# A change to a kernel

A Trainium2 kernel in raw Bass. Each change is traced through the code before it is run; then its result is given, and at the end why.

## The inputs

The reference program's inputs, by name, type and shape:

~~~text
x: float32 [8, 256, 1024]
ctx_4096: float32 [8, 256, 1024]
pos_BxS2: int32 [8, 256]
mask_BxSxS2_ik0: int32 [8, 256, 256]
L0_xattn_Wq: float32 [1024, 4096]
L0_xattn_Wk: float32 [1024, 1024]
L0_xattn_Wv: float32 [1024, 1024]
L0_xattn_Wo: float32 [4096, 1024]
L0_ffn_qweight: int32 [128, 1024]
L0_ffn_qzeros: int32 [8, 128]
L0_ffn_scales: float32 [8, 1024]
L0_ffn_bias: float32 [1024]
~~~

## The kernel

This version passes the check below. Parts that the changes do not touch are left out, as marked.

~~~python
from contextlib import ExitStack
import numpy as np
import concourse.bass as bass
from concourse import mybir
ALU = mybir.AluOpType
ACT = mybir.ActivationFunctionType
F32 = mybir.dt.float32
F32R = mybir.dt.float32r
I32 = mybir.dt.int32
U8 = mybir.dt.uint8
AX = mybir.AxisListType
P = 128
E = 1024
KT = E // P
B, S = 8, 256
H, KVH, D = 32, 8, 128
HD2 = D // 2
HALVES = 2
HB = B // HALVES
HT = HB * S
TT = HT // P
CT = 512
NW = 512
PAIRS = H // 2
UPG = 8
UNITS_B = HALVES * HB * PAIRS
TAIL = UNITS_B - HB
MAX_POS, THETA = 1024, 10000.0
SCALE = float(np.float32(1.0) / np.sqrt(np.float32(D)))
MASKED = -1e30
EPS = 1e-5
BITS = 4
NIB = 32 // BITS
GS = 128
L_M1, L_M7, L_M5, L_M2, L_M6, A11, A22 = range(7)
M1, M7, M4, M5, M3, M2, M6 = range(7)
BK_S, BK_Q, BK_T, BK_O = (0, 4), 2, 4, 6
# ... lines 38 to 44 stand in the diff
    steps = np.arange(0, D, 2, dtype=np.float32) / np.float32(D)
    inv_freq = np.float32(1) / np.power(THETA, steps.astype(np.float64)).astype(np.float32)
    freqs = np.arange(MAX_POS, dtype=np.float32)[:, None] * inv_freq[None]
    cos = np.cos(freqs.astype(np.float64)).astype(np.float32)
    sin = np.sin(freqs.astype(np.float64)).astype(np.float32)
    return np.concatenate([cos, cos, sin, -sin], axis=1)
def build(nc, x, ctx_t, x_tiles, x_pieces, pos, mask, wq, wk, wv, wo, qweight, qzeros, scales, bias, table, ident, out):
    x_rows = x.rearrange("b s e -> (b s) e").rearrange("(r p) e -> r p e", p=P)
    o_rows = out.rearrange("b s e -> (b s) e").rearrange("(r p) e -> r p e", p=P)
    mask_rows = mask.rearrange("(h b) (q p) k -> h p b q k", p=P, b=HB)
    with ExitStack() as stack:
        def sem(name):
            return stack.enter_context(nc.semaphore(name))
        def dram(name, shape):
            return nc.dram_tensor(name, shape, F32, kind="Internal").ap()
        def sb(name, shape, dt):
            return stack.enter_context(nc.sbuf_tensor(name, shape, dt))
        identity = sb("identity", [P, P], F32)
        xring = [sb(f"xring{i}", [P, E], F32) for i in range(2)]
        wraw = [sb(f"wraw{i}", [P, E], F32) for i in range(2)]
        idx = sb("idx", [P, 2 * TT], I32)
# ... lines 66 to 73 left out
        ps = stack.enter_context(nc.psum_tensor("ps", [P, 8, NW], F32))
        with ExitStack() as early:
# ... lines 76 to 78 left out
            wq_t = sb_ab("wq_t", [P, 2, KT, 2, D], F32R)
# ... lines 80 to 82 left out
            scores = sb_ab("scores", [P, HB * 2 * NW], F32)
            probs = sb_ab("probs", [P, 2, 2, 2, S], F32)
            rope_tmp = sb_ab("rope_tmp", [P, 2, NW], F32)
# ... lines 86 to 90 left out
        with ExitStack() as late:
# ... lines 92 to 94 left out
            b_parts = sb_c("b_parts", [P, 2, 2, NW], F32R)
            dense = sb_c("dense", [P, 4, E], F32)
            rows = sb_c("rows", [P, 16, E], F32)
# ... lines 98 to 100 left out
            spare = sb_c("spare", [P, 8, NW], F32)
# ... lines 102 to 130 left out
        rope_half = [rope_tmp, s_buf[:, 0:2 * NW].rearrange("p (a n) -> p a n", a=2)]
# ... lines 132 to 136 left out
        w_raw = [b[:, :].rearrange("p (k d) -> p k d", k=KT) for b in wraw]
# ... lines 138 to 161 left out
        out_stored = sem("out_stored")
        c_hi, c_lo, wv_hi, wv_lo = sem("c_hi"), sem("c_lo"), sem("wv_hi"), sem("wv_lo")
        w_hi, w_lo = sem("w_hi"), sem("w_lo")
        kv_done, kv_hi, kv_lo = sem("kv_done"), sem("kv_hi"), sem("kv_lo")
# ... lines 166 to 172 left out
        q_done, q_rot, q_sum, q_hi, q_lo = sem("q_done"), sem("q_rot"), sem("q_sum"), sem("q_hi"), sem("q_lo")
# ... lines 174 to 186 left out
        ffn_done, ffn_added, biased = sem("ffn_done"), sem("ffn_added"), sem("biased")
# ... lines 188 to 203 left out
            return (k // 4) * 16
        def row_tile(r):
            tset, half, bb, qt = r // 8, r // 4 % 2, r // 2 % 2, r % 2
            return (half * HB + bb * 2 + tset) * 2 + qt
        M_LEFT = (L_M1, L_M7, A22, L_M5, A11, L_M2, L_M6)
        RIGHT_SUMS = {M1: ALU.add, M7: ALU.add, M4: ALU.subtract, M3: ALU.subtract, M6: ALU.add}
        EVEN, ODD = 0, 8
        M_TO = {M1: ((ODD, 1, ALU.add),),
                M7: ((EVEN, 0, ALU.add),),
                M4: ((EVEN, 0, ALU.add), (ODD, 0, ALU.add)),
                M5: ((EVEN, 0, ALU.subtract), (EVEN, 1, ALU.add)),
                M3: ((EVEN, 1, ALU.add), (ODD, 1, ALU.add)),
                M2: ((ODD, 0, ALU.add), (ODD, 1, ALU.subtract)),
                M6: ((ODD, 1, ALU.add),)}
        def spared(m):
            return len(M_TO[m]) == 2, sum(len(M_TO[i]) == 2 for i in range(m))
        def rights_in(s):
            n = s // 2 + 1
            return (n + min(n, PAIRS // 2)) * 16
        def sums_before(s):
# ... lines 224 to 229 stand in the diff
            def load_ring(item):
                if item >= 2:
                    sp.wait_ge(c_lo, item - 1)
                if C_WV1 <= item < C_H1:
                    sp.dma_start(cring_wv[item % 2], wv[1, item - C_WV1]).then_inc(c_in[item % 2], 16)
                elif item >= C_WV0:
                    sp.dma_start(cring_wv[item % 2], wv[0, item - C_WV0]).then_inc(c_in[item % 2], 16)
                else:
                    t = item if item < TT else item - C_H1 + TT
                    sp.dma_start(cring[item % 2], ctx_t[t]).then_inc(c_in[item % 2], 16)
            def load_head(i, src):
                if i >= 2:
                    sp.wait_ge(w_lo, i - 1)
                sp.dma_start(w_raw[i % 2], src).then_inc(raw_in[i % 2], 16)
            def load_rows(t):
                if t >= 2:
                    sp.wait_ge(ln_chain, 2 * t - 2)
                sp.dma_start(xring[t % 2][:, :], x_rows[t]).then_inc(x_in[t % 2], 16)
            def load_piece(i):
                if i < 2:
# ... lines 250 to 340 left out
            for s in range(4):
                sp.wait_ge(kv_stored[s], UNITS_A // 4 * 16)
# ... lines 343 to 374 left out
            def attention(G, half, first=False, last=False, switch=False):
                g, nh = (0, 1) if switch else (G - half * 8 + 1, half)
                for u8 in range(UPG):
# ... lines 378 to 387 left out
                    if b < 2 and not (last and par == 0) and not last:
                        src = wq[(2 * (p + 2) + b) % H] if switch else wq[G * 4 + (2 * par + 4 + b - 32 * half)]
                        sp.wait_ge(w_lo, G * 4 + (2 * par + b + 19))
                        sp.dma_start(w_raw[b], src).then_inc(raw_in[b], 16)
# ... lines 392 to 421 left out
            def load_step(s):
                m, p = s // PAIRS, s % PAIRS
                if s < 2:
                    sp.wait_ge(x_lo, TT)
                    sp.wait_ge(w_lo, 80)
# ... lines 427 to 437 left out
                if m == M1:
                    sp.dma_start(raw[:, 0:NW], wo[p, 0, :, 0:NW]).then_inc(right_in[s % 2], 16)
                    sp.dma_start(raw[:, NW:E], wo[p, 1, :, NW:E]).then_inc(right_in[s % 2], 16)
                elif m in (M7, M6):
                    sp.dma_start(raw[:, :], wo[p, 1 if m == M7 else 0]).then_inc(right_in[s % 2], 16)
                elif m == M4:
                    sp.dma_start(blocks, wo[p, :, :, 0:NW].rearrange("j d c -> d j c")).then_inc(right_in[s % 2], 16)
                elif m == M3:
                    sp.dma_start(blocks, wo[p, :, :, NW:E].rearrange("j d c -> d j c")).then_inc(right_in[s % 2], 16)
                elif m == M5:
                    sp.dma_start(raw[:, 0:NW], wo[p, 1, :, NW:E]).then_inc(right_in[s % 2], 16)
                else:
                    sp.dma_start(raw[:, 0:NW], wo[p, 0, :, 0:NW]).then_inc(right_in[s % 2], 16)
# ... lines 451 to 457 left out
            for s in range(4, STEPS):
                load_step(s)
                if s in (5, 7):
                    q = 62 + (s - 5) // 2
                    store_outputs(q, 31, q % 2)
                if s in (6, 9):
                    q = 62 + (s - 6) // 3
                    store_sums(q, 31, q % 2)
                if s < 20:
                    r = (s - 4 + 8) % 16
                    sp.dma_start(rows[:, r, :], x_rows[row_tile(r)]).then_inc(rows_in[r // 8], 16)
                if s == 20:
                    sp.dma_start(packed, qweight).then_inc(dense_in, 16)
                if s == 21:
                    sp.dma_start(scale_rows, scales.rearrange("r (a n) -> r a n", a=1).broadcast_to([KT, P // KT, E])
                                 ).then_inc(dense_in, 16)
                if s == 22:
                    sp.dma_start(zero_words[:, :],
                                 qzeros.rearrange("g (a w) -> g a w", a=1).broadcast_to([KT, P // KT, E // NIB])
                                 ).then_inc(dense_in, 16)
                if s == 23:
# ... lines 479 to 487 stand in the diff
            def kv_bank(k):
                if k >= 4:
                    if is_value(k - 4):
                        pe.wait_ge(kv_lo, k - 3)
                    else:
                        pe.wait_ge(k_rot, keys_before(k - 4) + 1)
                return ps[:, BK_KV[k % 4], :]
            def value_unit(k, items=None, first=False):
                t = k % TT
                bank = kv_bank(k)
                for i in range(KT):
                    if first and i % 2 == 0:
                        pe.wait_ge(wv_lo, i // 2 + 1)
                    if items is not None and i % 2 == 0:
                        pe.wait_ge(c_lo, items + i // 2 + 1)
                    mm = products(pe, bank, lambda i: [act_v[:, l, i, t * P:(t + 1) * P] for l in range(2)],
                                  lambda i: [wv_parts[:, i, l, :] for l in range(2)], [i], 0, KT - 1)
                mm.then_inc(kv_done, 1)
            def key_unit(k, head):
                c = k % 2
                if c == 0:
                    pe.wait_ge(w_lo, head + 1)
                products(pe, kv_bank(k), lambda i: [wq_t[:, head % 2, i, l, :] for l in range(2)],
# ... lines 511 to 538 left out
                if 2 <= t < 6:
                    table_fill(t + 2)
            for u in range(16):
                key_unit(K_H1 + u, KVH + u // 2)
            for t in range(TT):
                value_unit(V_H1_N0 + t, items=C_WV0 if t == 0 else None)
            def query(pair, i, part, m, pieces=None):
                j, c = i % 2, i // 2
                if part == 0:
                    if i < 2:
                        pe.wait_ge(w_lo, pair * 2 + (17 + j))
                    pe.wait_ge(q_rot, m - 1)
                for k0 in (4 * part, 4 * part + 2):
                    if pieces is not None:
                        pe.wait_ge(next_lo, pieces + k0 // 2 + 1)
                    mm = products(pe, ps[:, BK_Q + j, :], lambda k: [wq_t[:, j, k, l, :] for l in range(2)],
                                  lambda k: [act_v[:, l, k, c * CT:(c + 1) * CT] for l in range(2)],
                                  range(k0, k0 + 2), 0, KT - 1)
                if part == 1:
                    mm.then_inc(q_done, 1)
            def score(G, u8, first=False, fresh=False):
# ... lines 560 to 566 stand in the diff
                    pe.wait_ge(k_in[b], G * 16 + 16)
                if not fresh:
                    pe.wait_ge(max_done, G * 16 + (2 * u8 - 2))
                for j in range(2):
                    for qt in range(2):
                        q0 = b % 2 * S + qt * P
                        mm = products(pe, ps[:, BK_S[u8 % 2] + j, qt * S:(qt + 1) * S],
                                      lambda k: [q_parts[:, c, j, l, q0:q0 + P] for l in range(2)],
                                      lambda k: [k_parts[:, b, l, :] for l in range(2)], [0], 0, 0)
                    mm.then_inc(s_done, 1)
            def weigh(G, u8, fresh=False, tail=False):
                par, b = u8 // 4, u8 % 4
                if par == 0:
                    pe.wait_ge(v_in[b], G * 16 + 16)
                if not fresh:
                    pe.wait_ge(o_copied, G * UPG + (u8 - 1))
                if tail:
                    pe.wait_ge(tail_lo, u8 - 3)
                else:
                    pe.wait_ge(pt_lo, G * UPG + (u8 + 1))
                products(pe, ps[:, BK_O + u8 % 2, :], lambda k: [v_parts[:, b, k, l, :] for l in range(2)],
# ... lines 588 to 601 left out
                            mm = pe.transpose(bank[:, 2 * j + qt], probs[:, par, j, qt, kt * P:(kt + 1) * P], identity[:, :])
                mm.then_inc(tail_turned, 1)
            def attention(G, first=False, switch=False, last=False):
                for u8 in range(UPG):
                    i, pair = u8 % 4, G * 2 + (u8 // 4 + 1)
                    if u8 < UPG - 1:
                        score(G, u8 + 1, fresh=first and u8 == 0)
                    elif not last:
                        score(G + 1, 0)
                    if last and u8 >= 4:
                        if u8 < 6:
                            weigh(G, u8 - 2)
                        if u8 > 4:
                            weigh(G, u8 - 1, tail=True)
                        turn(u8)
                        continue
                    pieces = 2 * (u8 - 4) if switch and u8 in (4, 6) else None
                    query(pair, i, 0, G * UPG + (u8 + 4), pieces)
                    if u8 >= 2:
                        weigh(G, u8 - 2, fresh=first and u8 < 4)
                    elif not first:
# ... lines 623 to 640 stand in the diff
            attention(7, switch=True)
            with pe.Fori(8, 15) as G:
                attention(G)
            attention(15, last=True)
            def block_step(m, p, s, slot):
                pe.wait_ge(left_lo, s + 1)
                pe.wait_ge(right_lo, s + 1)
                ends = isinstance(p, int) and p == PAIRS - 1
                begins = isinstance(p, int) and p == 0
                onto = m == M7
                for i in range(8):
                    if begins:
                        if m > 0:
                            pe.wait_ge(m_out, 8 * (m - 1) + i + 1)
                        elif i == 0:
                            pe.wait_ge(max_done, 2 * UNITS_B)
                        elif i == 4:
                            weigh(15, UPG - 1, tail=True)
                        elif i == 6:
                            pe.wait_ge(o_copied, UNITS_B)
                    lh, ll = [a_parts[:, slot, l, i * P:(i + 1) * P] for l in range(2)]
# ... lines 662 to 687 left out
            def dense(r):
                pe.wait_ge(y_lo, 2 * r + 2)
                for n in range(2):
# ... lines 691 to 693 left out
                    else:
                        pe.wait_ge(ffn_added, 2 * (r - 2) + n + 1)
                    products(pe, ps[:, bank, :], lambda k: [x2t[r % 2][:, l, k, :] for l in range(2)],
                             lambda k: [w_parts[:, k, l, n * NW:(n + 1) * NW] for l in range(2)],
# ... lines 698 to 707 left out
        def _(act):
# ... lines 709 to 719 left out
            def head_hi(i, count, freed=None):
                act.wait_ge(raw_in[i % 2], count)
                if freed is not None:
                    act.wait_ge(*freed)
                act.activation(wq_t[:, i % 2, :, 0, :], w_raw[i % 2], ACT.Copy).then_inc(w_hi, 1)
# ... lines 725 to 729 left out
            def store_unit(k):
                act.wait_ge(kv_lo, k + 1)
                src = kv_out[k % 4].bitcast(F32)
                if is_value(k):
# ... lines 734 to 736 left out
                    dst = v_dram[b, :, kt, :, n * NW:(n + 1) * NW]
# ... lines 738 to 741 left out
            def key_hi(k, count):
                act.wait_ge(k_sum, count)
# ... lines 744 to 757 left out
            def split_next(i):
                act.wait_ge(q_done, 62 + 2 * (i // 4))
# ... lines 760 to 766 left out
            for t in range(TT):
                if t + 2 < TT:
                    ring_hi(t + 2)
                if t in (4, 5):
                    head_hi(t - 4, 16)
# ... lines 772 to 776 left out
            for u in range(16):
# ... lines 778 to 780 left out
                if u % 2 == 1:
                    head_hi(g + 2, (g + 2) // 2 * 16 + 16, (kv_done, K_H0 + u + 1))
# ... lines 783 to 795 left out
            for u in range(16):
# ... lines 797 to 799 left out
                if u % 2 == 1:
                    head_hi(KVH + g + 2, (KVH + g + 2) // 2 * 16 + 16, (kv_done, K_H1 + u + 1))
# ... lines 802 to 807 left out
            store_unit(UNITS_A - 1)
            def query_hi(tile, m, scored=None):
                j, c = tile
                act.wait_ge(q_sum, m + 1)
                if scored is not None:
                    act.wait_ge(s_done, scored)
                act.activation(q_parts[:, c, j, 0, :], rope_tmp[:, 0, :], ACT.Copy).then_inc(q_hi, 1)
# ... lines 815 to 844 left out
            def step_hi(s):
                if s < 2:
                    act.wait_ge(q_done, 128)
# ... lines 848 to 855 left out
                act.activation(b_parts[:, s % 2, 0, :], wraw[s % 2][:, 0:NW], ACT.Copy).then_inc(right_hi, 1)
            def attention(G, first=False, last=False, switch=False):
                for u8 in range(UPG):
                    b = u8 % 4
                    tail = last and u8 >= 4
                    if b == 0 and not tail:
                        head_hi(1, G * 32 + (u8 // 4 * 16 + 10 * 16), (q_done, G * UPG + (u8 + 4)))
                    if b == 3 and not last:
                        head_hi(0, G * 32 + (u8 // 4 * 16 + 11 * 16), (q_done, G * UPG + (u8 + 4)))
# ... lines 865 to 867 left out
                    if not (last and u8 >= 5):
                        i = (u8 + 3) % 4
                        scored = G * 16 + (2 * (u8 + 1 - i) + (0 if i < 2 else 4))
                        query_hi(TILES[i], G * UPG + (u8 + 3), None if first and u8 == 0 else scored)
                    if u8 < UPG - 1:
                        nxt, nG = u8 + 1, G
                    else:
                        nxt, nG = 0, G + 1
                    if not (last and u8 == UPG - 1):
                        if last and u8 > 4:
                            act.wait_ge(tail_turned, u8 - 4)
                        elif not (first and u8 == 0):
                            act.wait_ge(squared, G * UPG + u8)
                        exponents(nG, nxt)
                    if last and u8 <= 4 or not last:
                        if u8 > 0:
                            turned_hi(G, u8 - 1, first=first and u8 < 3)
                        elif not first:
                            turned_hi(G - 1, UPG - 1)
                    if tail:
                        tail_high(u8)
                    if last and u8 in (5, 6):
                        step_hi(u8 - 5)
                    if not (last and u8 == UPG - 1):
# ... lines 892 to 901 stand in the diff
            attention(0, first=True)
            with act.Fori(1, 7) as G:
                attention(G)
            attention(7, switch=True)
            with act.Fori(8, 15) as G:
                attention(G)
            attention(15, last=True)
            def dense_hi(i):
                if i == 0:
                    for s in range(2):
                        act.wait_ge(o_stored[s], 32 * 32)
                    act.wait_ge(sums_stored, 64 * 16)
                act.wait_ge(wf_full, i + 1)
                act.activation(w_parts[:, i, 0, :], w_full, ACT.Copy).then_inc(wf_hi, 1)
            def product_copied(m, n):
                if n > 0:
                    act.wait_ge(m_added, 8 * n)
                for i in range(8):
                    if i < 7:
                        act.wait_ge(m_done, 7 * m + i + 1)
                    else:
                        act.wait_ge(step_done, (m + 1) * PAIRS)
                    act.activation(spare[:, i, :], ps[:, i, :], ACT.Copy).then_inc(m_spared, 1)
            for s in range(2, STEPS):
                step_hi(s)
                if s % PAIRS == 0:
# ... lines 928 to 935 stand in the diff
            def dense_fill_hi(f):
                r, k = f // 2, 4 * (f % 2)
                act.wait_ge(y_done, f + 1)
                if r < 2:
                    act.wait_ge(step_done, STEPS - 1 + r)
                else:
                    act.wait_ge(ffn_done, 2 * (r - 1))
                act.activation(x2t[r % 2][:, 0, k:k + 4, :], ps[:, f % 2, :].rearrange("p (k t) -> p k t", k=4),
                               ACT.Copy).then_inc(y_hi, 1)
            for f in range(32):
                dense_fill_hi(f)
                if f == 11:
                    act.wait_ge(ln_var, 3)
                    act.activation(ln_tmp[:, 1, 8:16], ln_tmp[:, 0, 8:16], ACT.Sqrt).then_inc(ln_root, 1)
        @block.vector
        def _(dve):
            chain = [0]
            def ring_lo(item):
                dve.wait_ge(c_hi, item + 1)
                if C_WV1 <= item < C_H1 or item >= C_WV0:
                    a = item - (C_WV1 if item < C_H1 else C_WV0)
# ... lines 957 to 962 left out
                dve.tensor_tensor(dst, src, hi.bitcast(F32), ALU.subtract).then_inc(c_lo, 1)
            def head_lo(i):
                dve.wait_ge(w_hi, i + 1)
                dve.tensor_tensor(wq_t[:, i % 2, :, 1, :], w_raw[i % 2], wq_t[:, i % 2, :, 0, :].bitcast(F32),
                                  ALU.subtract).then_inc(w_lo, 1)
            def value_lo(k):
                dve.wait_ge(kv_hi, k + 1)
                dve.tensor_tensor(kv_out[k % 4][:, 1, :], ps[:, BK_KV[k % 4], :], kv_out[k % 4][:, 0, :].bitcast(F32),
                                  ALU.subtract).then_inc(kv_lo, 1)
# ... lines 972 to 983 left out
            def key_rot(k):
                dve.wait_ge(kv_done, k + 1)
                dve.wait_ge(kv_lo, k - 1)
                rotate(rope_half[k % 2], BK_KV[k % 4], k % 2, k_rot)
            def key_lo(k):
                dve.wait_ge(kv_hi, k + 1)
                dve.scalar_tensor_tensor(kv_out[k % 4][:, 1, :], rope_half[k % 2][:, 0, :], SCALE,
                                         kv_out[k % 4][:, 0, :].bitcast(F32), ALU.mult, ALU.subtract).then_inc(kv_lo, 1)
            def tile_stats(t, src):
                for n in range(2):
                    op = dve.bn_stats(stats[:, t, n, :], src[:, n * NW:(n + 1) * NW])
# ... lines 995 to 1020 left out
            def tile_lo(t):
                dve.wait_ge(x_hi, t + 1)
                dve.tensor_tensor(act_v[:, 1, :, t * P:(t + 1) * P], x_tile[t % 4],
                                  act_v[:, 0, :, t * P:(t + 1) * P].bitcast(F32), ALU.subtract).then_inc(x_lo, 1)
            def rest_of_next(i):
                dve.wait_ge(next_hi, i + 1)
                dve.tensor_tensor(next_rows(i, 1), next_raw[i % 4], next_rows(i, 0).bitcast(F32),
                                  ALU.subtract).then_inc(next_lo, 1)
# ... lines 1029 to 1033 left out
            for a in range(4):
                dve.wait_ge(wv_hi, a + 1)
                dve.tensor_tensor(wv_parts[:, 2 * a:2 * a + 2, 1, :], wv_raw[a],
                                  wv_parts[:, 2 * a:2 * a + 2, 0, :].bitcast(F32), ALU.subtract).then_inc(wv_lo, 1)
# ... lines 1038 to 1044 left out
            for t in range(TT):
                if t + 2 < TT:
                    ring_lo(t + 2)
                if t in (4, 5):
                    head_lo(t - 4)
# ... lines 1050 to 1056 left out
            for u in range(16):
# ... lines 1058 to 1063 left out
                if u % 2 == 1:
                    head_lo(u // 2 + 2)
# ... lines 1066 to 1082 left out
            for u in range(16):
# ... lines 1084 to 1086 left out
                if u % 2 == 1:
                    head_lo(KVH + u // 2 + 2)
# ... lines 1089 to 1094 left out
            def query_rot(bank, c, m, first=False):
                dve.wait_ge(q_done, m + 1)
                if not first:
                    dve.wait_ge(q_lo, m)
                rotate(rope_tmp, BK_Q + bank, c, q_rot)
            def set_mask(b, half):
                dve.tensor_scalar(mask_add[:, b, :], mask8[:, half, b, :], 0, MASKED, ALU.is_equal, ALU.mult).then_inc(mask_set, 1)
            def masked(G, u8, half, fresh=False):
                par, b = u8 % 2, u8 % 4
                if not fresh:
# ... lines 1105 to 1119 left out
            def step_lo(s):
                dve.wait_ge(left_hi, s + 1)
                dve.tensor_tensor(a_parts[:, s % 2, 1, :], xring[s % 2][:, :], a_parts[:, s % 2, 0, :].bitcast(F32),
                                   ALU.subtract).then_inc(left_lo, 1)
# ... lines 1124 to 1129 left out
            def out_copy(G, u8, fresh=False):
                par, slot = u8 % 2, u8 // 2 % 2
                dve.wait_ge(av_done, G * UPG + (u8 + 1))
                if par == 0 and not fresh:
# ... lines 1134 to 1137 left out
            def next_head_lo(j, count):
                dve.wait_ge(w_hi, count)
                dve.tensor_tensor(wq_t[:, j, :, 1, :], w_raw[j], wq_t[:, j, :, 0, :].bitcast(F32),
                                  ALU.subtract).then_inc(w_lo, 1)
            def tail_low(u8):
                for kt in range(2):
# ... lines 1144 to 1146 left out
                    op = dve.tensor_tensor(lo, ps[:, bank, :].rearrange("p (a n) -> p a n", a=4), hi.bitcast(F32), ALU.subtract)
                op.then_inc(tail_lo, 1)
            def attention(G, half, first=False, switch=False, fresh_masks=False, last=False):
                for u8 in range(UPG):
                    b = u8 % 4
                    tail = last and u8 >= 4
                    if not (last and u8 >= 5):
                        if switch and u8 in (5, 7):
                            dve.wait_ge(rope_in[(u8 - 5) // 2], 32)
                        query_rot((u8 + 3) % 2, TILES[(u8 + 3) % 4][1], G * UPG + (u8 + 3))
# ... lines 1157 to 1166 left out
                    if not (last and u8 == UPG - 1):
                        masked(nG, nxt, nh, fresh=first and u8 == 0 or last and nxt >= 6)
                    if switch and u8 in (2, 4, 5, 6):
                        rest_of_next((0, None, 3, 4, 7)[u8 - 2])
                    if b == 0 and not tail:
                        next_head_lo(1, G * 4 + (2 * (u8 // 4) + 20))
                    if b == 3 and not last:
                        next_head_lo(0, G * 4 + (2 * (u8 // 4) + 21))
# ... lines 1175 to 1177 left out
                        if u8 > 4:
                            out_copy(G, u8 - 1)
                    elif u8 >= 2:
                        out_copy(G, u8 - 2, fresh=first and u8 < 6)
                    elif not first:
                        out_copy(G - 1, UPG + u8 - 2)
                    if not (last and u8 == UPG - 1):
                        inverse_sum(nG, nxt)
                    if switch and u8 in (2, 3, 5):
                        rest_of_next((1, 2, None, 5)[u8 - 2])
                    if switch and u8 == 7:
                        set_mask(1, 1)
                    if fresh_masks and u8 < 2:
                        set_mask(2 + u8, 1)
                    if last and u8 in (6, 7):
                        step_lo(u8 - 6)
                    if tail:
                        tail_low(u8)
            dve.wait_ge(x_centred, 8)
            for b in range(HB):
                set_mask(b, 0)
# ... lines 1199 to 1206 stand in the diff
                attention(G, 0)
            attention(7, 0, switch=True)
            attention(8, 1, fresh_masks=True)
            with dve.Fori(9, 15) as G:
                attention(G, 1)
            attention(15, 1, last=True)
            out_copy(15, UPG - 1)
            def product_out(m):
                two, before = spared(m)
                for i in range(8):
                    if two:
                        dve.wait_ge(m_spared, 8 * before + i + 1)
                    elif i < 7:
                        dve.wait_ge(m_done, 7 * m + i + 1)
                    else:
                        dve.wait_ge(step_done, (m + 1) * PAIRS)
                    base, n, op = M_TO[m][0]
                    dst = rows[:, base + i, n * NW:(n + 1) * NW]
                    if op == ALU.add:
                        dve.tensor_tensor(dst, ps[:, i, :], dst, ALU.add).then_inc(m_out, 1)
                    else:
                        dve.tensor_tensor(dst, dst, ps[:, i, :], ALU.subtract).then_inc(m_out, 1)
            def product_again(m, i):
                base, n, op = M_TO[m][1]
                dst = rows[:, base + i, n * NW:(n + 1) * NW]
                dve.tensor_tensor(dst, dst, spare[:, i, :], op).then_inc(m_added, 1)
            def dense_full(i):
                if i > 0:
                    dve.wait_ge(wf_lo, i)
                dve.tensor_scalar(w_full.bitcast(I32), packed, BITS * i, 2 ** BITS - 1, ALU.logical_shift_right,
                                  ALU.bitwise_and).then_inc(dq_step, 1)
                dve.wait_ge(dq_step, 2 * i + 1)
                dve.tensor_tensor(w_full, w_full.bitcast(I32), zeros_f, ALU.subtract).then_inc(dq_step, 1)
                dve.wait_ge(dq_step, 2 * i + 2)
                dve.tensor_tensor(w_full, w_full, scale_rows, ALU.mult).then_inc(wf_full, 1)
            def dense_lo(i):
                dve.wait_ge(wf_hi, i + 1)
                dve.tensor_tensor(w_parts[:, i, 1, :], w_full, w_parts[:, i, 0, :].bitcast(F32),
                                  ALU.subtract).then_inc(wf_lo, 1)
            def y_normalize(r):
                if r >= 4:
                    dve.wait_ge(y_done, 2 * (r - 4) + 2)
                dve.tensor_scalar(xn[r % 4].rearrange("p (j r) -> p j r", j=NIB),
                                  rows[:, r, :].rearrange("p (r j) -> p j r", j=NIB),
                                  mean_var[:, r, 0:1], inv_std[:, r:r + 1], ALU.subtract, ALU.mult).then_inc(y_norm, 1)
            def row_stats(r):
                tile_stats(r, rows[:, r, :])
            for s in range(2, STEPS):
                if s % PAIRS == 1 and s > PAIRS:
                    m = s // PAIRS - 1
                    if m == M1:
                        dve.wait_ge(rows_in[1], 8 * 16)
                    if m == M7:
                        dve.wait_ge(rows_in[0], 8 * 16)
                    product_out(m)
                step_lo(s)
                if s > PAIRS and 2 <= s % PAIRS < 6:
                    if spared(s // PAIRS - 1)[0]:
                        for i in range(2):
                            product_again(s // PAIRS - 1, 2 * (s % PAIRS - 2) + i)
                if s == 24:
                    dve.wait_ge(dense_in, 48)
                    for i in range(NIB):
                        dve.tensor_scalar(zeros_f.rearrange("p (w i) -> p w i", i=NIB)[:, :, i], zero_words[:, :],
                                          BITS * i, 2 ** BITS - 1, ALU.logical_shift_right,
# ... lines 1272 to 1282 stand in the diff
                    inverse_std(1, 0, 8)
                if 94 <= s < 98:
                    y_normalize(s - 94)
            product_out(M6)
            def dense_fill_lo(f):
                r, k = f // 2, 4 * (f % 2)
                dve.wait_ge(y_hi, f + 1)
                dve.tensor_tensor(x2t[r % 2][:, 1, k:k + 4, :], ps[:, f % 2, :].rearrange("p (k t) -> p k t", k=4),
                                  x2t[r % 2][:, 0, k:k + 4, :].bitcast(F32), ALU.subtract).then_inc(y_lo, 1)
            for f in range(4):
                dense_fill_lo(f)
            for r in range(16):
                if 1 <= r < 4:
                    for t in range(5 + 3 * r, min(8 + 3 * r, 16)):
                        row_stats(t)
                if r == 4:
                    inverse_std(2, 8, 8)
                for n in range(2):
                    dve.wait_ge(ffn_done, 2 * r + n + 1)
                    if n == 0:
                        dve.wait_ge(biased, r + 1)
                    dst = rows[:, r, n * NW:(n + 1) * NW]
                    dve.tensor_tensor(dst, ps[:, 2 + 2 * (r % 2) + n, :], dst, ALU.add).then_inc(ffn_added, 1)
# ... lines 1306 to 1311 left out
        def _(pool):
# ... lines 1313 to 1332 left out
            def centre_piece(i):
# ... lines 1334 to 1336 left out
                pool.tensor_tensor(x_pair[i % 4], x_pair[i % 4], mean, ALU.subtract).then_inc(x_centred, 1)
            def centre_tile(t):
                pool.wait_ge(x_in[t % 4], (10 if t % 4 < 2 else 2) * 16 + (t // 4 + 1) * 16)
                mean = moments[0][:, 0, t * P:(t + 1) * P].rearrange("p (a t) -> p a t", a=1).broadcast_to([P, KT, P])
                pool.tensor_tensor(x_tile[t % 4], x_tile[t % 4], mean, ALU.subtract).then_inc(x_centred, 1)
            pool.wait_ge(idx_ready, 1)
            gather(0)
            pool.wait_ge(tb_done, 4)
            gather(1)
            for u in range(16):
                rope_sum(rope_half[u % 2], k_rot, u + 1, k_sum)
            scale_rope(0)
            scale_rope(1)
            for u in range(16):
                rope_sum(rope_half[u % 2], k_rot, 16 + u + 1, k_sum)
                if 2 <= u < 10:
                    centre_piece(u - 2)
                elif 11 <= u < 15:
                    centre_tile(u - 11)
            for t in range(4, TT):
                centre_tile(t)
            def query_lo(tile, m):
                j, c = tile
# ... lines 1360 to 1369 stand in the diff
                pool.tensor_tensor(lo, pt_raw[:, u8 % 2, :], hi.bitcast(F32), ALU.subtract).then_inc(pt_lo, 1)
            def combine(q, slot, part, fresh=False):
                a11, a12, a21, a22 = [o_buf[:, slot, a, j, :] for a in range(2) for j in range(2)]
                if part == 0:
                    pool.wait_ge(o_copied, q * 2 + 2)
                    if not fresh:
                        pool.wait_ge(sums_stored, q * 16)
                    pool.tensor_tensor(s_sums[:, L_M1, :], a11, a22, ALU.add)
                    pool.tensor_tensor(s_sums[:, L_M7, :], a12, a22, ALU.subtract)
                else:
                    pool.tensor_tensor(s_sums[:, L_M5, :], a11, a12, ALU.add)
                    pool.tensor_tensor(s_sums[:, L_M2, :], a21, a22, ALU.add)
                    pool.tensor_tensor(s_sums[:, L_M6, :], a21, a11, ALU.subtract).then_inc(comb_done, 1)
            def step_lo(s):
                pool.wait_ge(right_hi, s + 1)
                pool.tensor_tensor(b_parts[:, s % 2, 1, :], wraw[s % 2][:, 0:NW], b_parts[:, s % 2, 0, :].bitcast(F32),
                                  ALU.subtract).then_inc(right_lo, 1)
            def right_summed(s):
                m = s // PAIRS
                if m not in RIGHT_SUMS:
                    return
                pool.wait_ge(right_in[s % 2], rights_in(s))
                one, two = wraw[s % 2][:, 0:NW], wraw[s % 2][:, NW:E]
                if m == M4:
                    one, two = two, one
                pool.tensor_tensor(wraw[s % 2][:, 0:NW], one, two, RIGHT_SUMS[m]).then_inc(right_sum, 1)
            def attention(G, first=False, last=False):
                for u8 in range(UPG):
                    if not (last and u8 >= 6):
                        if u8 >= 2:
                            turned_lo(G, u8 - 2)
                        elif not first:
                            turned_lo(G - 1, UPG + u8 - 2)
                    if not (last and u8 >= 5):
                        rope_sum(rope_tmp, q_rot, G * UPG + (u8 + 4), q_sum)
                    qq = (u8 - 4) // 2
                    if not (first and qq < 0):
                        combine(G * 4 + qq, qq % 2, u8 % 2, fresh=first and qq == 0)
                    if not (last and u8 >= 5):
                        query_lo(TILES[(u8 + 3) % 4], G * UPG + (u8 + 3))
                    if last and u8 in (2, 3):
                        right_summed(u8 - 2)
                    if last and u8 in (6, 7):
# ... lines 1413 to 1421 stand in the diff
            attention(7)
            with pool.Fori(8, 15) as G:
                attention(G)
            attention(15, last=True)
            right_summed(2)
            for s in range(2, STEPS):
                step_lo(s)
                if s + 1 < STEPS:
                    right_summed(s + 1)
                if s in (3, 4, 6, 7):
                    q = 62 + (s - 3) // 3
                    combine(q, q % 2, s % 3)
            pool.wait_ge(bias_in, 16)
            for r in range(16):
                pool.wait_ge(y_norm, r + 1)
                pool.tensor_tensor(rows[:, r, :], rows[:, r, :], bias_rows[:, :], ALU.add).then_inc(biased, 1)
_INS = ["x", "ctx_4096", "x_tiles", "x_pieces", "pos_BxS2", "mask_BxSxS2_ik0", "L0_xattn_Wq", "L0_xattn_Wk", "L0_xattn_Wv",
        "L0_xattn_Wo", "L0_ffn_qweight", "L0_ffn_qzeros", "L0_ffn_scales", "L0_ffn_bias"]
def laid_out(inputs):
    x = np.asarray(inputs["x"])
    tiles = x.reshape(HALVES * TT, P, KT, P)[:TT].transpose(0, 3, 2, 1)
# ... lines 1443 to 1449 left out
    a["L0_xattn_Wv"] = a["L0_xattn_Wv"].reshape(KT // 2, 2, P, 2, NW).transpose(3, 0, 2, 1, 4)
# ... lines 1451 to 1465 left out
~~~

## The check

Each version is built for the chip and then run in the instruction-level simulator with its race detector on. The run must end, and the outputs must be finite and agree with the reference within bounds. A version can fail by a data race, a semaphore race, a deadlock, NaN or inf, wrong values, a read of memory that it has not written, or a refusal by the build. The simulator fills memory that was never written with NaN and refuses most reads of bytes that still belong to an earlier tile.

## Change 1, to the kernel above

~~~diff
--- before.py
+++ after.py
@@ -38,7 +38,6 @@
 BK_KV = (6, 7, 0, 1)
 UNITS_A = 64
 V_H0_N0, K_H0, V_H0_N1, V_H1_N1, K_H1, V_H1_N0 = 0, 8, 24, 32, 40, 56
-FIRST_TILES = ((0, 0), (0, 1), (1, 0), (1, 1))
 TILES = ((0, 0), (1, 0), (0, 1), (1, 1))
 C_H0, C_WV1, C_H1, C_WV0 = 0, 8, 12, 20
 def rope_table():
@@ -224,6 +223,7 @@
             m, p = s // PAIRS, s % PAIRS
             return sum(PAIRS for i in range(m) if i in RIGHT_SUMS) + (p if m in RIGHT_SUMS else 0)
         STEPS = 7 * PAIRS
+        DENSE_AT = (25, 28, 34, 37, 40, 43, 54, 57)
         @block.sync
         def _(sp):
             sp.dma_start(identity[:, :], ident).then_inc(ident_in, 16)
@@ -479,9 +479,15 @@
                     sp.dma_start(bias_rows[:, :], bias.rearrange("(a n) -> a n", a=1).broadcast_to([P, E])
                                  ).then_inc(bias_in, 16)
             for r in range(16):
-                sp.wait_ge(ffn_added, 2 * r + 2)
-                sp.dma_start(o_rows[row_tile(r)], rows[:, r, :]).then_inc(out_stored, 16)
-            sp.wait_ge(out_stored, 16 * 16)
+                if r < 15:
+                    sp.wait_ge(ffn_added, 2 * r + 2)
+                    sp.dma_start(o_rows[row_tile(r)], rows[:, r, :]).then_inc(out_stored, 16)
+                else:
+                    for n in range(2):
+                        sp.wait_ge(ffn_added, 2 * r + n + 1)
+                        sp.dma_start(o_rows[row_tile(r)][:, n * NW:(n + 1) * NW], rows[:, r, n * NW:(n + 1) * NW]
+                                     ).then_inc(out_stored, 16)
+            sp.wait_ge(out_stored, 17 * 16)
         @block.tensor
         def _(pe):
             pe.wait_ge(ident_in, 16)
@@ -560,7 +566,7 @@
                 par, b = u8 // 4, u8 % 4
                 c = b // 2
                 if first:
-                    pe.wait_ge(q_lo, 3)
+                    pe.wait_ge(q_lo, 2)
                 elif b % 2 == 0:
                     pe.wait_ge(q_lo, G * UPG + (4 * par + 2 * c + 2))
                 if par == 0:
@@ -623,18 +629,19 @@
                         weigh(G - 1, UPG + u8 - 2)
                     query(pair, i, 1, G * UPG + (u8 + 4), pieces)
             pe.wait_ge(x_lo, TT // 2)
-            for m, (j, c) in enumerate(FIRST_TILES):
-                if m == 1:
+            for m, (j, c) in enumerate(TILES):
+                if m == 2:
                     pe.wait_ge(x_lo, TT)
                 if c == 0:
                     pe.wait_ge(w_lo, 17 + j)
                 if m >= 2:
                     pe.wait_ge(q_rot, m - 1)
+                if m == 3:
+                    pe.wait_ge(kv_lo, UNITS_A)
+                    score(0, 0, first=True, fresh=True)
                 products(pe, ps[:, BK_Q + m % 2, :], lambda k: [wq_t[:, j, k, l, :] for l in range(2)],
                          lambda k: [act_v[:, l, k, c * CT:(c + 1) * CT] for l in range(2)],
                          range(KT), 0, KT - 1).then_inc(q_done, 1)
-            pe.wait_ge(kv_lo, UNITS_A)
-            score(0, 0, first=True, fresh=True)
             attention(0, first=True)
             with pe.Fori(1, 7) as G:
                 attention(G)
@@ -892,10 +899,10 @@
                         scaled(nG, nxt)
             act.wait_ge(ident_in, 16)
             act.activation(row_sum[:, 0, 0, 0:1], identity[:, 0:1], ACT.Exp)
-            query_hi(FIRST_TILES[0], 0)
-            head_hi(0, 10 * 16, (q_done, 2))
-            query_hi(FIRST_TILES[1], 1)
-            query_hi(FIRST_TILES[2], 2)
+            query_hi(TILES[0], 0)
+            query_hi(TILES[1], 1)
+            head_hi(0, 10 * 16, (q_done, 3))
+            query_hi(TILES[2], 2)
             exponents(0, 0)
             scaled(0, 0)
             act.wait_ge(rope_stored, 32)
@@ -928,8 +935,8 @@
                     two, n = spared(s // PAIRS - 1)
                     if two:
                         product_copied(s // PAIRS - 1, n)
-                if s >= 26 and s % 3 == 2 and s < 50:
-                    dense_hi((s - 26) // 3)
+                if s - 1 in DENSE_AT:
+                    dense_hi(DENSE_AT.index(s - 1))
                 if s == 92:
                     act.wait_ge(ln_var, 2)
                     act.activation(ln_tmp[:, 1, 0:8], ln_tmp[:, 0, 0:8], ACT.Sqrt).then_inc(ln_root, 1)
@@ -1199,8 +1206,9 @@
             for c in range(2):
                 dve.wait_ge(rope_in[c], 16)
             for m in range(3):
-                query_rot(m % 2, FIRST_TILES[m][1], m, first=(m == 0))
+                query_rot(m % 2, TILES[m][1], m, first=(m == 0))
             masked(0, 0, 0, fresh=True)
+            next_head_lo(0, 19)
             inverse_sum(0, 0)
             attention(0, 0, first=True)
             with dve.Fori(1, 7) as G:
@@ -1272,11 +1280,10 @@
                                           ALU.bitwise_and).then_inc(z_step, 1)
                 if s == 25:
                     dve.wait_ge(z_step, NIB)
-                if 25 <= s < 49:
-                    if s % 3 == 1:
-                        dense_full((s - 25) // 3)
-                    if s % 3 == 2:
-                        dense_lo((s - 26) // 3)
+                if s in DENSE_AT:
+                    dense_full(DENSE_AT.index(s))
+                if s - 1 in DENSE_AT:
+                    dense_lo(DENSE_AT.index(s - 1))
                 if 82 <= s < 90:
                     row_stats(s - 82)
                 if s == 92:
@@ -1360,10 +1367,6 @@
                 pool.wait_ge(q_hi, m + 1)
                 pool.tensor_tensor(q_parts[:, c, j, 1, :], rope_tmp[:, 0, :], q_parts[:, c, j, 0, :].bitcast(F32),
                                    ALU.subtract).then_inc(q_lo, 1)
-            def head_lo(j, count):
-                pool.wait_ge(w_hi, count)
-                pool.tensor_tensor(wq_t[:, j, :, 1, :], w_raw[j], wq_t[:, j, :, 0, :].bitcast(F32),
-                                   ALU.subtract).then_inc(w_lo, 1)
             def turned_lo(G, u8):
                 pool.wait_ge(pt_hi, G * UPG + (u8 + 1))
                 hi, lo = [probs_t[u8 % 2][:, l, :, :, :].rearrange("p a k n -> p (a k n)") for l in range(2)]
@@ -1413,9 +1416,7 @@
                         step_lo(u8 - 6)
             for m in range(3):
                 rope_sum(rope_tmp, q_rot, m + 1, q_sum)
-                query_lo(FIRST_TILES[m], m)
-                if m == 0:
-                    head_lo(0, 19)
+                query_lo(TILES[m], m)
             attention(0, first=True)
             with pool.Fori(1, 7) as G:
                 attention(G)
~~~

### Trace

1. Hunks in order.
 - `FIRST_TILES` goes; `TILES` = ((0,0),(1,0),(0,1),(1,1)) also serves the prologue.
 - `DENSE_AT`, eight step numbers, is new.
 - SP: output row 15 is stored in two halves, and the final wait is 17*16 on `out_stored`.
 - PE: `score(..., first)` waits `q_lo` 2 instead of 3. The prologue runs in `TILES` order, with `x_lo` TT awaited at m == 2. `score(0, 0)` and its `kv_lo` wait precede the m == 3 product.
 - ACT: `head_hi(0, 160)` waits `q_done` 3 and stands after `query_hi` of tile 1. `dense_hi` follows `DENSE_AT`.
 - DVE: `query_rot` takes `TILES`, `next_head_lo(0, 19)` is added after `masked(0, 0, 0)`, and the dense steps follow `DENSE_AT`.
 - Pool: `head_lo` and its one shown call are removed; `query_lo` takes `TILES`.

2. PE prologue by hand.
 - m=0 is (j0,c0): `w_lo` 17, bank 2, tokens 0..511, with `x_lo` ≥ 4 awaited first.
 - m=1 is (1,0): `w_lo` 18, bank 3, the same tokens.
 - m=2 is (0,1): `x_lo` 8, `q_rot` 1, bank 2 again.
 - m=3 is (1,1): `q_rot` 2, then the score, then bank 3.
 The c == 1 tiles are the ones that need tokens 512..1023, and both come after `x_lo` TT. Bank 2 is rewritten only after rotation 0, and bank 3 only after rotation 1, since DVE reads `BK_Q + m % 2`. Operands and banks match.

3. Does m=1 now reach bank 3 too early, having lost the `x_lo` TT wait? The old m=1 used bank 3 after that wait. Any earlier users of banks 2 and 3 (moment work) lie in omitted lines. `x_lo` ≥ 4 and `w_lo` 18 remain; the latter follows `head_hi(KVH+g+2, ..., (kv_done, K_H1+u+1))`, hence all the key units. The moments feed the centring that comes before `x_lo`, and `centre_tile` and `centre_piece` read `moments` from SBUF. No printed line shows a late reader of bank 3; this stays a small residue.

4. Which q tiles does `score(0, 0)` read? With u8=0, b=0 and c=0, it reads `q_parts[:, 0, j, l, q0:q0+P]` for j=0,1: tiles (0,0) and (1,0). These are now m=0 and m=1. Pool's `query_lo(TILES[m], m)` raises `q_lo` to 2 after them, and `query_hi(TILES[0], 0)`, `query_hi(TILES[1], 1)` write the same c, j. A wait of 2 is exact. `score(0, 1)` also uses c=0; `score(0, 2)` waits `q_lo` 4, which covers m=2 and m=3.

5. Can the score before product 3 close a cycle? It needs `q_lo` 2, `kv_lo` 64 and `k_in[0]` 16. `q_lo` 2 needs `q_done` 2, already issued. DVE's `query_rot` m=2 needs `q_done` 3, issued before the score, and `q_lo` 2. `kv_lo` 64 comes from DVE work ahead of its query prologue, as the old order on DVE shows. Banks 0 and 1 were KV banks and are free at `kv_lo` 64. The G=0 keys: SP's `attention` uses `g = G - half*8 + 1`, the next head, so the first keys are loaded before it; that loading code is left out.

6. The head for pair 1 in `wq_t[:, 0]`: its old readers are the j=0 products, m=0 and m=2. `head_hi(0, 10 * 16, (q_done, 3))` waits for exactly the third product. `next_head_lo(0, 19)` then waits `w_hi` 19, so its write of the low half is behind the same wait. Slot 1 is read by m=1 and m=3, and the attention's `head_hi(1, ...)` waits `q_done` 4. Both halves are covered.

7. `w_lo` 19 now rises on DVE after `masked(0, 0, 0)`, later than on Pool. Who waits for it? PE's `query(1, i=0)` comes after `score(0, 1)`; SP's `sp.wait_ge(w_lo, ... + 19)` at G=0, u8=0 precedes the reload of `w_raw[0]`. Neither supplies anything `masked(0, 0)` needs: that waits on the score of step 5. `next_head_lo` needs ACT's `head_hi`, which ACT runs before `exponents(0, 0)`, so `inverse_sum(0, 0)` behind it can still be met. DVE raises 19 and then 20 in queue order, so no two engines feed the count around it; Pool's removed block held only `w_hi` 19, which moved along with it. The chain ends without a loop.

8. ACT order: `query_hi` 0, `query_hi` 1, `head_hi` at `q_done` 3, `query_hi` 2. Product 2 needs only `q_rot` 1 and `x_lo` 8, so `head_hi` is released. `rope_tmp` is rewritten by rotation m only after `q_lo` m. In attention u8=0, tile 3 uses m=3 and bank (0+3)%2=1, equal to product 3's bank. At u8=1, `query_hi(TILES[0])` waits `s_done` 4, the two c=0 units. Those values suit this order.

9. Operands of the moved subtract: `wq_t` and `w_raw` are SBUF and the same expression already runs on DVE in `next_head_lo`, so it is legal there. `wq_t[:, 0, :, 1, :]` starts at partition 0 like its inputs.

10. Dense schedule. Fulls run at 25, 28, 34, 37, 40, 43, 54, 57; highs and lows run at 26, 29, 35, ..., 58.
 - First: DVE s=25 waits `z_step`, then `dense_full(0)` raises `wf_full` 1. ACT at s=26 does `step_hi(26)`, then `dense_hi(0)`; DVE at 26 does `step_lo(26)`, then `dense_lo(0)` on `wf_hi` 1.
 - Middle: index 5 at 43/44, then a gap. ACT at 48 copies product 2, DVE at 49 adds it, and 50..53 run `product_again`.
 - Last: index 7 at 57 waits `wf_lo` 7 from 55; its low part is at 58.
 All eight indices appear once, in order, so `dq_step` 2i+1 and 2i+2 still hold.

11. Could the later dense steps meet a reuse of `packed`, `scale_rows` or `w_full`? The last use moves from 47 to 58. The next printed normalisation is at s=94, row statistics at 82, and the SP loads after 23 are `load_step` alone as far as printed. Where those views lie is left out, but no printed write falls in 48..58 on them; `spare` and `rows` are separate allocations from `dense`. PE's `dense(r)` waits `y_lo`, raised after all lows on DVE.

12. Output: for r=15, waits of 31 and 32 match `ffn_added` after n=0 and n=1; each DMA reads the half just added and writes disjoint DRAM columns. 15 + 2 = 17 DMAs of 16 each make 272 = `17 * 16`. The DMA pages of the Trainium skill say that only the full increment shows that all data landed; this final wait requires the full total.

13. Weighing: no failure follows from printed lines. The riskiest new access is the rewrite of `wq_t[:, 0]` while the prologue products use it, closed by `head_hi(0, 10 * 16, (q_done, 3))`. What remains is hidden aliasing: bank 3 before m=1, and the dense buffers until step 58. The forecast is a pass.

Verdict before the run: it passes the check (chance of passing: 88 in 100).

### Result

The version passed the check. It also gave the right result on a Trainium2 chip.

## Why change 1 passed

A near version failed with a semaphore race:

~~~text
SemaphoreRace: DVE (I-10281) increments semaphore 165:w_lo from 19 to 20 and is not ordered after SP (I-252)'s wait for it >= 19, which can be met by Pool (I-12414) (incremented it to 19) and also by this update: on hardware the wait may pass after either.
~~~

From that version to this one:

~~~diff
--- before.py
+++ after.py
@@ -1209,4 +1209,5 @@
                 query_rot(m % 2, TILES[m][1], m, first=(m == 0))
             masked(0, 0, 0, fresh=True)
+            next_head_lo(0, 19)
             inverse_sum(0, 0)
             attention(0, 0, first=True)
@@ -1367,8 +1368,4 @@
                 pool.tensor_tensor(q_parts[:, c, j, 1, :], rope_tmp[:, 0, :], q_parts[:, c, j, 0, :].bitcast(F32),
                                    ALU.subtract).then_inc(q_lo, 1)
-            def head_lo(j, count):
-                pool.wait_ge(w_hi, count)
-                pool.tensor_tensor(wq_t[:, j, :, 1, :], w_raw[j], wq_t[:, j, :, 0, :].bitcast(F32),
-                                   ALU.subtract).then_inc(w_lo, 1)
             def turned_lo(G, u8):
                 pool.wait_ge(pt_hi, G * UPG + (u8 + 1))
@@ -1421,6 +1418,4 @@
                 rope_sum(rope_tmp, q_rot, m + 1, q_sum)
                 query_lo(TILES[m], m)
-                if m == 2:
-                    head_lo(0, 19)
             attention(0, first=True)
             with pool.Fori(1, 7) as G:
~~~

The moved head split could most easily have broken at `w_lo`. At G=0 SP reloads the raw head behind `sp.wait_ge(w_lo, G * 4 + (2 * par + b + 19))`, which is 19 for the first trip. The added `next_head_lo(0, 19)` makes the increment to 19, and `next_head_lo(1, G * 4 + (2 * (u8 // 4) + 20))` makes the one to 20. Both now stand in DVE's queue in that order.

The near version kept the split on Pool, `if m == 2:` / `head_lo(0, 19)`, after the last prologue `query_lo`. No printed wait of DVE before its own split depends on that Pool instruction: `q_lo` 3 is raised before it. So Pool (I-12414) and DVE (I-10281) were unordered, and the message says SP (I-252)'s wait for 19 may pass after either. Passing after DVE's update would let SP overwrite `w_raw[0]` before Pool had subtracted from it.

The kernel before the change also used Pool, but at `m == 0`. Its next `query_lo` raised `q_lo` to 2, and DVE's `dve.wait_ge(q_lo, m)` at m=2 ordered DVE's later increment behind it.

The rule is that an increment which a wait does not count, but which could also meet it in place of one that it counts, must be ordered after that wait or after the increments that it counts; the message reports a case with neither.

The trace in hindsight. The forecast was right. Step 7 decided it: it set 19 and 20 on one queue, "no two engines feed the count around it".

Step 3 rested on left-out lines for any earlier users of bank 3 and for `centre_piece`'s mean. Step 5 rested on left-out key loads, and on an unseen DVE order for `kv_lo` 64. A printed line closes the latter better: `store_unit(UNITS_A - 1)` waits for 64 on ACT ahead of every prologue `query_hi`, so `q_lo` 2 already implies it. Step 11 left the dense buffers' aliasing open.

The simulator pass reported no fault on bank 3 or the dense buffers, and the chip run gave the right result.

To carry over. When an instruction that increments a shared semaphore moves within or between queues, list every engine that increments it near each waited value, and find the line that orders those increments, or that orders the later one after the wait. In this case one queue supplied that order, where the near version had two unordered ones.
